# A change to a kernel

A Trainium2 kernel in raw Bass. Each change is traced through the code before it is run; then its result is given, and at the end why.

## The inputs

From the reference program:

~~~python
kernel_name = 'mk_decoder_preln_d1_seqx_r4_4a2bb2'
~~~

The reference program's inputs, by name, type and shape:

~~~text
x: float32 [16, 256, 256]
ctx_1024: float32 [16, 77, 256]
L0_attn_w_cq: float32 [256, 96]
L0_attn_g_qnorm: float32 [96]
L0_attn_w_dq_nope: float32 [96, 512]
L0_attn_w_dq_rope: float32 [96, 1024]
L0_attn_w_ckv: float32 [256, 32]
L0_attn_g_kvnorm: float32 [32]
L0_attn_w_dk_nope: float32 [32, 512]
L0_attn_w_dv: float32 [32, 512]
L0_attn_w_krope: float32 [256, 64]
L0_attn_w_imp: float32 [256, 1]
L0_attn_w_selk: float32 [256, 1536]
L0_attn_w_selv: float32 [256, 512]
L0_attn_w_wink: float32 [256, 1536]
L0_attn_w_winv: float32 [256, 512]
L0_attn_w_gate: float32 [256, 3]
L0_attn_w_proj: float32 [512, 256]
L0_xattn_Wq: float32 [256, 256]
L0_xattn_bq: float32 [256]
L0_xattn_Wk: float32 [256, 256]
L0_xattn_bk: float32 [256]
L0_xattn_Wv: float32 [256, 256]
L0_xattn_bv: float32 [256]
L0_xattn_Wo: float32 [256, 256]
L0_xattn_bo: float32 [256]
L0_ffn_w_gate: float32 [768, 256]
L0_ffn_w_up: float32 [768, 256]
L0_ffn_w_down: float32 [256, 768]
~~~

## The kernel

This version passes the check below. Parts that the changes do not touch are left out, as marked.

~~~python
from contextlib import ExitStack
import numpy as np
import concourse.bass as bass
from concourse import mybir
ALU = mybir.AluOpType
ACT = mybir.ActivationFunctionType
AX = mybir.AxisListType
F32 = mybir.dt.float32
BF16 = mybir.dt.bfloat16
P = 128
B, T, C = 16, 256, 256
TT, CT = T // P, C // P
HEADS, GROUP = 16, 4
GROUPS = HEADS // GROUP
PART = 32
# ... lines 16 to 18 left out
KEEP = 64
# ... lines 20 to 22 left out
XD = C // HEADS
XH = P // XD
INNER = 768
IT = INNER // P
# ... lines 27 to 43 left out
    def __init__(self, sem, per, first=0):
        self.sem, self.per, self.first = sem, per, first
    def wait(self, eng, b, k):
        assert k + self.first > 0
        eng.wait_ge(self.sem, b * self.per + k + self.first)
    def wait_all(self, eng, passes):
        eng.wait_ge(self.sem, passes * self.per + self.first)
def build(nc, io):
    with ExitStack() as outer:
        x1_dram = nc.dram_tensor("x1_scratch", (B, P, TT * C), F32, kind="Internal").ap()
        h_dram = nc.dram_tensor("h_scratch", (B, P, CT * T), F32, kind="Internal").ap()
        x2_dram = nc.dram_tensor("x2_scratch", (B, P, TT * C), F32, kind="Internal").ap()
        u_dram = nc.dram_tensor("u_scratch", (B, P, IT * T), F32, kind="Internal").ap()
        ident = outer.enter_context(nc.sbuf_tensor("ident", [P, P], F32))
        hmax = outer.enter_context(nc.sbuf_tensor("hmax", [P, 1], F32))
        self_attention(nc, io, x1_dram, ident, hmax)
        cross_attention(nc, io, x1_dram, h_dram, x2_dram, ident, hmax)
        feed_forward(nc, io, h_dram, x2_dram, u_dram, ident, hmax)
def self_attention(nc, io, x1_dram, ident, hmax):
    with ExitStack() as ctx:
        def sb(name, shape, dt=F32):
            return ctx.enter_context(nc.sbuf_tensor(name, shape, dt))
        def signal(name, per=1, first=0):
            return Signal(ctx.enter_context(nc.semaphore("s_" + name)), per, first)
        def prime(eng, *signals):
            for s in signals:
                eng.sem_inc(s.sem, s.first)
# ... lines 71 to 80 left out
        w_proj = sb("w_proj", [P, GROUPS, C])
# ... lines 82 to 86 left out
        before = sb("before", [P, TT, T])
# ... lines 88 to 91 left out
        xin = sb("xin", [P, TT, C])
        xres = sb("x_residual", [P, TT, C])
        stats = sb("stats", [P, TT, 6])
        meanvar = sb("meanvar", [P, TT, 2])
        vareps = sb("vareps", [P, TT])
        rstd = sb("rstd", [P, TT])
        xn = sb("xn", [P, TT, C])
        xnT = sb("xnT", [P, CT, T])
# ... lines 100 to 131 left out
        x1 = sb("x1", [P, TT, C])
        ps = ctx.enter_context(nc.psum_tensor("ps", [P, 8, 512], F32))
        flat = ps[:, 0:4, :].rearrange("p a b -> p (a b)")
        b4, b5, bO, bM = ps[:, 4, :], ps[:, 5, :], ps[:, 6, :], ps[:, 7, :]
        loads = [
# ... lines 137 to 141 left out
            (ident, "ident"),
# ... lines 143 to 151 left out
        s_xn = signal("ln_done", 2, first=1)
        s_xnT_ps = signal("xnT_ps", 1)
        s_xnT = signal("xnT", 1)
# ... lines 155 to 182 left out
        s_s = signal("scores", HEADS)
# ... lines 184 to 196 left out
        ahead = {
            4: ([], ["stats"]),
            6: ([], ["norm"]),
            8: (["xnT"], ["lat"]),
# ... lines 201 to 225 left out
        def bank_read(eng, b, step):
            if step == "xnT":
                s_xnT.wait(eng, b, 1)
# ... lines 229 to 255 left out
        def _(sp):
            prime(sp, *s_group, s_out)
            for tile, name in loads:
                src = io[name]
                dims = len(tile.shape)
                dst = tile[:, :] if dims == 2 else tile[:, :, :] if dims == 3 else tile[:, :, :, :]
                sp.dma_start(dst, src).then_inc(s_w.sem, 16)
# ... lines 263 to 272 left out
            def row(b, nxt):
                if nxt:
                    s_xn.wait(sp, b + 1, 0)
# ... lines 276 to 294 left out
        def _(pe):
            prime(pe, s_selT_ps)
            pe.wait_ge(s_w.sem, 16 * len(loads))
            pe.wait_ge(s_init.sem, 5)
            def normed_transposes(b):
                s_xn.wait(pe, b, 2)
                for i in range(TT):
                    for c in range(CT):
                        m = pe.transpose(halves[:, c, i * P:(i + 1) * P], xn[:, i, c * P:(c + 1) * P], ident[:, :])
                m.then_inc(s_xnT_ps.sem, 1)
            def latents(b):
                for i in range(TT):
                    for c in range(CT):
                        m = pe.matmul(bM[:, i * T:i * T + LC], xnT[:, c, i * P:(i + 1) * P], w_lat[:, c, :],
                                      start=(c == 0), stop=(c == CT - 1))
                m.then_inc(s_lat_ps.sem, 1)
            def importance(b):
                for c in range(CT):
                    m = pe.matmul(bM[:, 0:T], w_imp[:, c, :], xnT[:, c, :], start=(c == 0), stop=(c == CT - 1))
# ... lines 314 to 319 left out
            def latent_transposes(b):
                s_nlat.wait(pe, b, 4)
                for i in range(TT):
                    m = pe.transpose(bM[:, i * P:(i + 1) * P], nlat[:, i, :], ident[:, :])
                m.then_inc(s_nT_ps.sem, 1)
            def shared_key(b):
                for part in range(2):
                    for c in range(CT):
                        m = pe.matmul(halves[:, part, :], w_kr[:, c, part * P:(part + 1) * P],
                                      xnT[:, c, :], start=(c == 0), stop=(c == CT - 1))
# ... lines 330 to 336 left out
            def selected(b):
                s_pick.wait(pe, b, 2)
                for c in range(CT):
                    for i in range(TT):
                        m = pe.matmul(bM[:, c * KEEP:(c + 1) * KEEP], xn[:, i, c * P:(c + 1) * P],
                                      pick[:, i, :], start=(i == 0), stop=(i == TT - 1))
                m.then_inc(s_selT_ps.sem, 1)
            def head_values(b, k):
                i = k % 2
                if k < 2:
                    for c in range(CT):
                        m = pe.matmul(bM, xnT[:, c, i * P:(i + 1) * P], w_winv[:, c, :], start=(c == 0),
# ... lines 349 to 356 left out
            def task(b, g, n):
                col = lambda part: slice((g * PARTS + part) * P, (g * PARTS + part + 1) * P)
                if n == 0:
                    for part in (1, 2):
                        for c in range(CT):
                            m = pe.matmul(halves[:, part - 1, :], w_win[:, c, col(part)], xnT[:, c, :],
                                          start=(c == 0), stop=(c == CT - 1))
                elif n == 1:
                    pe.matmul(halves[:, 0, :], w_kn[:, g * P:(g + 1) * P], nT[:, :], start=True, stop=True)
                    for c in range(CT):
                        m = pe.matmul(halves[:, 1, :], w_win[:, c, col(0)], xnT[:, c, :],
# ... lines 368 to 378 left out
            makes = {"xnT": normed_transposes, "lat": latents, "srow": importance, "gate": gate_logits,
# ... lines 380 to 394 left out
            def scores(b, h):
# ... lines 396 to 419 left out
            def transposes(b, h):
# ... lines 421 to 427 left out
                for to, at in ((b4[:, 0:P], w0), (b4[:, P:2 * P], w1), (b4[:, 2 * P:3 * P], b0),
                               (b4[:, 3 * P:4 * P], b1), (b5[:, 0:P], w1 + P), (b5[:, P:2 * P], b1 + P)):
                    pe.transpose(to, p[:, at:at + P], ident[:, :])
                pe.transpose(b5[0:KEEP, 2 * P:3 * P], p[:, e0:e0 + KEEP], ident[:, :])
                pe.transpose(b5[0:KEEP, 3 * P:4 * P], p[:, e1:e1 + KEEP], ident[:, :]).then_inc(s_pt_ps.sem, 1)
# ... lines 433 to 448 left out
            def projection(b):
                s_o.wait(pe, b, GROUPS)
                for i in range(TT):
                    for g in range(GROUPS):
                        m = pe.matmul(bO[:, i * C:(i + 1) * C], OT[:, g, i * P:(i + 1) * P], w_proj[:, g, :],
                                      start=(g == 0), stop=(g == GROUPS - 1))
                m.then_inc(s_proj.sem, 1)
            def row(b, nxt):
                before = (b, (1, 3))
                for h in range(SLOTS):
                    before = make(steps(b, h, 0, nxt), before)
                    if h < HEADS:
                        scores(b, h)
# ... lines 462 to 472 left out
        def _(act):
            act.wait_ge(s_w.sem, 16 * len(loads))
            act.wait_ge(s_init.sem, 5)
            def copy(out, src, sig, scale=1.0):
                act.activation(out, src, ACT.Copy, scale=scale).then_inc(sig.sem, 1)
            def nope_copies(b, g, n):
                s_task_ps.wait(act, b, 4 * g + n + 1)
                gg = g % 2
                if n == 1:
                    s_group[gg].wait(act, b, GDMA * (g // 2))
                    act.activation(st[:, gg, 0, BC0:BC0 + T], halves[:, 0, :], ACT.Copy)
                    copy(st[:, gg, 0, WC0:WC0 + T], halves[:, 1, :], s_copy)
                if n == 3:
                    copy(st[:, gg, 0, QC:QC + T], halves[:, 0, :], s_copy, scale=DK ** -0.5)
                    copy(st[:, gg, 0, SC0:SC0 + KEEP], bM[:, T:T + KEEP], s_copy)
            def take(todo):
                for b, step in todo:
                    if step == "xnT":
                        s_xnT_ps.wait(act, b, 1)
                        copy(xnT[:, :, :].rearrange("p a b -> p (a b)"), bM, s_xnT)
                    elif step == "lat":
                        s_lat_ps.wait(act, b, 1)
                        copy(lat[:, :, :], halves[:, :, 0:LC], s_lat)
# ... lines 496 to 502 left out
                    elif step == "selT":
                        s_selT_ps.wait(act, b, 1)
                        copy(selT[:, :, :].rearrange("p a b -> p (a b)"), bM[:, 0:CT * KEEP], s_selT)
                    elif step in ("value0", "value1", "value2", "value3", "value4"):
                        k = int(step[5:])
                        s_v_ps.wait(act, b, k + 1)
                        rows = KEEP if k == 4 else P
                        copy(V[0:rows, k, :], bM[0:rows, :], s_v)
                    elif isinstance(step, tuple) and step[1] in (1, 3):
                        nope_copies(b, *step)
            def exps(b, h):
# ... lines 514 to 526 left out
            def evacuate(b, h):
                s_pt_ps.wait(act, b, h + 1)
                act.activation(PT[:, h % GROUP, 2 * T:3 * T], b5[:, 0:T], ACT.Copy)
                copy(PT[0:KEEP, h % GROUP, 3 * T:4 * T], b5[0:KEEP, T:2 * T], s_ptb)
            def row(b, nxt):
                for h in range(SLOTS):
                    take(steps(b, h, 0, nxt))
                    take(steps(b, h, 1, nxt))
                    if h < HEADS:
                        exps(b, h)
                    if values_due(h) is not None:
                        s_o_ps.wait(act, b, values_due(h) + 1)
                        copy(OT[:, values_due(h), :], bO[:, 0:T], s_o)
# ... lines 540 to 546 left out
        def _(pool):
            prime(pool, s_rot)
# ... lines 549 to 555 left out
            def inverse_root(b, k, out, src, n, ready, done):
                ready.wait(pool, b, k)
                pool.tensor_tensor(out, src, minus_half[:, 0:n], ALU.pow).then_inc(done.sem, 1)
# ... lines 559 to 562 left out
            def take(todo):
                for b, step in todo:
                    if step == "stats":
                        inverse_root(b, 1, rstd[:, :], vareps[:, :], TT, s_ve, s_rstd)
                    elif step == "ms":
                        inverse_root(b, 4, rlat[:, :, :].rearrange("p a b -> p (a b)"),
# ... lines 569 to 580 left out
            def scale(b, h):
                s_coef.wait(pool, b, h + 1)
                pool.tensor_tensor(held[:, 1 + h % 2:2 + h % 2], minus_half[:, 0:1], minus_half[:, 1:2], ALU.add)
                for i in (1, 0):
                    for a in (WIN, BASE, SEL):
# ... lines 586 to 588 left out
                        pool.tensor_scalar(p, p, coef[:, h % 2, c:c + 1], 1.0, ALU.mult, ALU.mult)\
# ... lines 590 to 601 left out
        def _(dve):
            prime(dve, s_x1, s_xn)
# ... lines 604 to 607 left out
            def statistics(b):
# ... lines 609 to 613 left out
                for i in range(TT):
                    dve.bn_aggr(meanvar[:, i, :], stats[:, i, :]).then_inc(s_mv.sem, 1)
                s_mv.wait(dve, b, 2)
                dve.tensor_scalar(vareps[:, :], meanvar[:, :, 1], LN_EPS, None, ALU.add).then_inc(s_ve.sem, 1)
            def norm(b):
                s_rstd.wait(dve, b, 1)
                s_selT_ps.wait(dve, b, 0)
                for i in range(TT):
                    dve.tensor_scalar(xn[:, i, :], xin[:, i, :], meanvar[:, i, 0:1], rstd[:, i:i + 1],
                                      ALU.subtract, ALU.mult).then_inc(s_xn.sem, 1)
            def mean_squares(b):
                s_lat.wait(dve, b, 1)
                s_rot.wait(dve, b, 0)
                for k, (i, n, a, z) in enumerate(latent_parts):
                    if k:
                        s_ms.wait(dve, b, k)
                    dve.tensor_tensor_reduce(sq[:, 0, 0:z - a], lat[:, i, a:z], lat[:, i, a:z],
                                             1.0 / (z - a), RMS_EPS, ALU.mult, ALU.add,
                                             ms[:, i, n:n + 1]).then_inc(s_ms.sem, 1)
            def normed_latents(b):
                s_rlat.wait(dve, b, 1)
                for i, n, a, z in latent_parts:
                    dve.tensor_scalar(nlat[:, i, a:z], lat[:, i, a:z], rlat[:, i, n:n + 1], None,
                                      ALU.mult).then_inc(s_nlat.sem, 1)
            def own_importance(b):
                s_srow.wait(dve, b, 1)
                for i in range(TT):
                    dve.tensor_tensor_reduce(junk[:, i, 0:P], srow[:, i * P:(i + 1) * P], ident[:, :], 1.0,
                                             0.0, ALU.mult, ALU.add, scol[:, i:i + 1]).then_inc(s_rankop.sem, 1)
            def ties(b):
# ... lines 644 to 647 left out
                for i in range(TT):
                    s_rankop.wait(dve, b, 3 + i)
                    dve.tensor_tensor_reduce(junk[:, i, :], junk[:, i, :], before[:, i, :], 1.0, 0.0,
                                             ALU.mult, ALU.add, tie[:, i:i + 1]).then_inc(s_rankop.sem, 1)
            def larger(b):
# ... lines 653 to 656 left out
                for i in range(TT):
                    s_rankop.wait(dve, b, 7 + i)
                    dve.tensor_reduce(cnt[:, i:i + 1], junk[:, i, :], AX.X, ALU.add)\
# ... lines 660 to 664 left out
            def pick_columns(b):
# ... lines 666 to 668 left out
                for i in range(TT):
                    dve.tensor_scalar(pick[:, i, :], iota64[:, :], rank[:, i:i + 1], chosen[:, i:i + 1],
                                      ALU.is_equal, ALU.mult).then_inc(s_pick.sem, 1)
            def products(b, k, src, table, width, scale=None):
# ... lines 673 to 676 left out
                dve.scalar_tensor_tensor(rot1[:, :, 0:width], src, one, cos, ALU.mult, ALU.mult)
                dve.scalar_tensor_tensor(rot2[:, 0, 0:width], src[:, 1, :], -one, sin, ALU.mult, ALU.mult)
                dve.scalar_tensor_tensor(rot2[:, 1, 0:width], src[:, 0, :], one, sin, ALU.mult, ALU.mult)\
# ... lines 680 to 690 left out
            takes = {"stats": statistics, "norm": norm, "ms": mean_squares, "nlat": normed_latents,
                     "scol": own_importance, "ties": ties, "larger": larger, "rank": pick_columns}
            def take(todo):
                for b, step in todo:
# ... lines 695 to 699 left out
                    elif step == "gate":
                        s_gate_ps.wait(dve, b, 1)
                        dve.tensor_reduce(gmax[:, :], bM[:, 0:3], AX.X, ALU.max, negate=True)\
                            .then_inc(s_gmax.sem, 1)
                    elif step == "gate_done":
# ... lines 705 to 707 left out
                        dve.tensor_scalar(gate[:, :], gexp[:, :], ginv[:, 0:1], None, ALU.mult)\
# ... lines 709 to 714 left out
            def maxima(b, h):
# ... lines 716 to 721 left out
                dve.tensor_reduce(m[:, 0:2], both(S1, T, T + KEEP), AX.X, ALU.max, negate=True)\
                    .then_inc(s_max.sem, 1)
                dve.tensor_reduce(m[:, 3:5], both(S0, P, P + KEEP), AX.X, ALU.max, negate=True)\
                    .then_inc(s_max.sem, 1)
                sel = S[:, S1 + T:S0 + P + KEEP].rearrange("p (a k) -> p a k", k=KEEP)
                dve.tensor_reduce(m[:, 2:6:3], sel[:, 0:8:7, :], AX.X, ALU.max, negate=True)\
                    .then_inc(s_max.sem, 1)
            def coefficients(b, h):
# ... lines 730 to 735 left out
                s_rinv.wait(dve, b, h + 1)
                dve.tensor_tensor(coef[:, h % 2, :].rearrange("p (a k) -> p a k", a=2),
                                  rinv[:, h % 2, :].rearrange("p (a k) -> p a k", a=2),
                                  gate[:, :].unsqueeze(1).to_broadcast([P, 2, 3]), ALU.mult)\
                    .then_inc(s_coef.sem, 1)
            def evacuate(b, h):
                s_pt_ps.wait(dve, b, h + 1)
                dve.tensor_copy(PT[:, h % GROUP, 0:2 * T], b4).then_inc(s_pta.sem, 1)
            def row(b, nxt):
                for h in range(SLOTS):
                    take(steps(b, h, 0, nxt))
                    if h < HEADS:
                        maxima(b, h)
                    take(steps(b, h, 1, nxt))
                    if 1 <= h <= HEADS:
                        coefficients(b, h - 1)
                    if LAG <= h < HEADS + LAG:
                        evacuate(b, h - LAG)
                s_proj.wait(dve, b, 1)
                s_xres.wait(dve, b, 16)
                s_out.wait(dve, b, 0)
                dve.tensor_tensor(x1[:, :, :].rearrange("p a b -> p (a b)"), bO,
                                  xres[:, :, :].rearrange("p a b -> p (a b)"), ALU.add).then_inc(s_x1.sem, 1)
            take([(0, s) for s in first_row])
            with dve.Fori(0, B - 1) as b:
                row(b, True)
            row(B - 1, False)
def cross_attention(nc, io, x1_dram, h_dram, x2_dram, ident, hmax):
    with ExitStack() as ctx:
        def sb(name, shape, dt=F32):
            return ctx.enter_context(nc.sbuf_tensor(name, shape, dt))
        def two(name, shape):
            return [sb(name + "_%d" % r, shape) for r in range(2)]
        def signals(name, per=1, first=0):
            return [Signal(ctx.enter_context(nc.semaphore("s_%s_%d" % (name, r))), per, first)
                    for r in range(2)]
        def prime(eng, *pairs):
            for pair in pairs:
                for s in pair:
                    eng.sem_inc(s.sem, s.first)
        w_x = sb("w_x", [P, 4, CT, C])
        own16 = sb("own16", [P, XH])
        xb = sb("xb", [P, 2, CT])
        xrow = sb("xrow", [P, 2, C])
        minus_half = sb("minus_half2", [P, TT])
        x1 = two("x1", [P, TT, C])
        x1b = two("x1b", [P, TT, C])
        ctxT = two("ctxT", [P, CT, CTX])
        stats = two("stats2", [P, 2, TT, 6])
        meanvar = two("meanvar2", [P, 2, TT, 2])
# ... lines 786 to 792 stand in the diff
        Vz = two("Vz", [CTX, HEADS // 2, 2, 2, XD])
        q2 = two("q2", [P, CT, T])
        nmax2 = two("nmax2", [P, HEADS])
        P2 = two("P2", [P, TT, HEADS, CTX])
        rs2 = two("rs2", [P, TT, HEADS])
        ri2 = two("ri2", [P, TT, HEADS])
        PT2 = two("PT2", [P, HEADS, T])
        O2T = two("O2T", [P, CT, T])
        x2 = two("x2", [P, TT, C])
        hT = two("hT", [P, CT, T])
        hm = two("hm", [P, 1])
        ps = ctx.enter_context(nc.psum_tensor("ps_x", [P, 8, 512], F32))
        bank = lambda r, n: ps[:, 4 * r + n, :]
        loads = [(w_x, "w_x"), (own16, "own16"), (xb, "xb"), (xrow, "xrow")]
        s_w = ctx.enter_context(nc.semaphore("s_x_weights"))
        s_init = ctx.enter_context(nc.semaphore("s_x_init"))
# ... lines 809 to 835 stand in the diff
        s_hmax = Signal(ctx.enter_context(nc.semaphore("s_h_running_max")), 2, first=1)
        s_out = signals("x_stored", 32, first=1)
        PAIRS = B // 2
        STAGES = 10
        def rows(eng, early, first, second):
            def period(old, new, nxt):
                for k in range(STAGES):
                    for row, stages in ((old, second), (new, first), (nxt, early)):
                        if row:
                            for step in stages.get(k, []):
                                step(*row)
            period(None, None, (0, 0))
            period(None, (0, 0), (0, 1))
            with eng.Fori(0, PAIRS - 1) as b:
                period((b, 0), (b, 1), (b + 1, 0))
                period((b, 1), (b + 1, 0), (b + 1, 1))
            period((PAIRS - 1, 0), (PAIRS - 1, 1), None)
            period((PAIRS - 1, 1), None, None)
        def tile(step, i):
            return lambda b, r: step(b, r, i)
        block = ctx.enter_context(nc.Block())
        @block.sync
        def _(sp):
            prime(sp, s_out)
            for tile, name in loads:
                dims = len(tile.shape)
                dst = tile[:, :] if dims == 2 else tile[:, :, :] if dims == 3 else tile[:, :, :, :]
                sp.dma_start(dst, io[name]).then_inc(s_w, 16)
            def load(b, r):
                s_x1b[r].wait(sp, b, 0)
# ... lines 866 to 879 stand in the diff
                load(0, r)
            with sp.Fori(0, PAIRS - 1) as b:
                for r in range(2):
                    load(b + 1, r)
                    store(b, r)
            for r in range(2):
                store(PAIRS - 1, r)
            for r in range(2):
# ... lines 888 to 894 stand in the diff
                s_t2[r].wait(pe, b, 0)
                for f in range(CT):
# ... lines 897 to 920 stand in the diff
                        m = pe.matmul(bank(r, 3)[:, f * T:(f + 1) * T], w_x[:, 0, c, f * P:(f + 1) * P],
                                      xnT[r][:, c, :], start=(c == 0), stop=(c == CT - 1))
# ... lines 923 to 933 stand in the diff
                                      Kbd[r][:, f, 4 * n:4 * n + 4, :].rearrange("p a b -> p (a b)"),
                                      start=True, stop=True)
# ... lines 936 to 942 stand in the diff
                        s_t2[r].wait(pe, b, k - 1)
                    for m4 in range(4):
                        m = pe.transpose(bank(r, n % 2)[0:CTX, m4 * P:(m4 + 1) * P],
                                         P2[r][:, i, 4 * n + m4, :], ident[:, :])
                    m.then_inc(s_t2_ps[r].sem, 1)
            def values(b, r):
                s_t2[r].wait(pe, b, 8)
                for w in range(2):
                    for pair in range(HEADS // 2):
                        j, f = pair % 4, pair // 4
                        m = pe.matmul(bank(r, 2)[32 * j:32 * (j + 1), f * T:(f + 1) * T],
                                      Vz[r][:, pair, w, :, :].rearrange("p a b -> p (a b)"),
                                      PT2[r][0:CTX, 2 * pair + w, :], start=(w == 0 and f == 0), stop=(w == 1),
                                      skip_group_check=True)
                m.then_inc(s_o2_ps[r].sem, 1)
            def output(b, r):
                s_o2[r].wait(pe, b, 1)
                for i in range(TT):
                    for f in range(CT):
# ... lines 962 to 983 stand in the diff
                for n in range(4):
                    s_t2_ps[r].wait(act, b, 4 * i + n + 1)
                    copy(PT2[r][0:CTX, 4 * n:4 * n + 4, i * P:(i + 1) * P],
                         bank(r, n % 2)[0:CTX, :].rearrange("p (h t) -> p h t", h=4), s_t2[r])
# ... lines 988 to 995 stand in the diff
            prime(pool, s_x1b)
            for r in range(2):
                pool.memset(Vz[r][:, :, :, :, :], 0.0).then_inc(s_init, 1)
            pool.memset(minus_half[:, :], -0.5).then_inc(s_init, 1)
            pool.wait_ge(s_w, 16 * len(loads))
            pool.wait_ge(s_init, 3)
            def inverse_root(b, r, k):
                s_ln[k][r].wait(pool, b, 5)
                pool.tensor_tensor(rstd[r][:, k, :], vareps[r][:, k, :], minus_half[:, :], ALU.pow)\
                    .then_inc(s_rstd[k][r].sem, 1)
# ... lines 1006 to 1017 stand in the diff
                m.then_inc(s_kbd[r].sem, 1)
            def normalise(b, r, i):
                s_r2[r].wait(pool, b, 2 * i + 2)
# ... lines 1021 to 1027 stand in the diff
        def _(dve):
            prime(dve, s_x2)
            dve.sem_inc(s_hmax.sem, s_hmax.first)
            dve.wait_ge(s_w, 16 * len(loads))
            dve.wait_ge(s_init, 3)
            def statistics(b, r, k):
                src = (x2 if k else x1)[r]
                (s_x2 if k else s_in)[r].wait(dve, b, 1 if k else 32)
                for i in range(TT):
                    dve.bn_stats(stats[r][:, k, i, :], src[:, i, :]).then_inc(s_ln[k][r].sem, 1)
                s_ln[k][r].wait(dve, b, 2)
                dve.tensor_copy(held[r][:, 0:1], stats[r][:, k, 0, 0:1])
                for i in range(TT):
                    dve.bn_aggr(meanvar[r][:, k, i, :], stats[r][:, k, i, :]).then_inc(s_ln[k][r].sem, 1)
                s_ln[k][r].wait(dve, b, 4)
                dve.tensor_scalar(vareps[r][:, k, :], meanvar[r][:, k, :, 1], LN_EPS, None, ALU.add)\
                    .then_inc(s_ln[k][r].sem, 1)
# ... lines 1045 to 1070 stand in the diff
                    m = dve.tensor_scalar(q2[r][:, f, :], bank(r, 3)[:, f * T:(f + 1) * T], xb[:, 0, f:f + 1],
                                          XD ** -0.5, ALU.add, ALU.mult)
                m.then_inc(s_q2[r].sem, 1)
            def shift(b, r, i):
# ... lines 1075 to 1082 stand in the diff
            def sums(b, r, i):
                s_e2[r].wait(dve, b, i + 1)
                dve.tensor_reduce(rs2[r][:, i, :], P2[r][:, i, :, :], AX.X, ALU.add).then_inc(s_r2[r].sem, 1)
                s_r2[r].wait(dve, b, 2 * i + 1)
                dve.reciprocal(ri2[r][:, i, :], rs2[r][:, i, :]).then_inc(s_r2[r].sem, 1)
            def residual(b, r):
                s_y2_ps[r].wait(dve, b, 1)
                s_x1b[r].wait(dve, b, 1)
                s_out[r].wait(dve, b, 0)
                dve.tensor_tensor(x2[r][:, :, :].rearrange("p a b -> p (a b)"), bank(r, 3),
# ... lines 1093 to 1106 stand in the diff
    with ExitStack() as ctx:
        def sb(name, shape, dt=F32):
            return ctx.enter_context(nc.sbuf_tensor(name, shape, dt))
        def signal(name, per=1, first=0):
            return Signal(ctx.enter_context(nc.semaphore("s_" + name)), per, first)
        def prime(eng, *signals):
            for s in signals:
                eng.sem_inc(s.sem, s.first)
        NB = INNER * C // P // BLK
        WC = INNER * C // P
        G = sb("G", [P, B, IT * T])
        wT = [sb("wgT", [P, CT, INNER]), sb("wuT", [P, CT, INNER]), sb("wdT", [P, IT, C])]
        wn = sb("wn", [P, WC])
        wq = sb("wq", [P, WC])
        wmax = sb("wmax", [P, NB])
        wscale = sb("wscale", [P, NB])
        winv = sb("winv", [P, NB])
        hin = sb("hin", [P, 2, CT * T])
        hq = sb("hq", [P, 2, CT * T])
        ubuf = sb("ubuf", [P, 2, IT * T])
        t1 = sb("t1", [P, IT * T])
        t2 = sb("t2", [P, IT * T])
        t3 = sb("t3", [P, IT * T])
        am = sb("am", [P, IT, 2])
        amc = sb("amc", [P, 2])
        held = sb("held3", [P, 1])
        run = sb("run", [P, 4])
        tot = sb("tot", [P, 5])
        sc = sb("sc", [P, 5])
        raw = sb("raw", [P, 5])
        inv = sb("inv", [P, 5])
        tmp = sb("tmp", [P, 5])
        xres = sb("xres", [P, 2, TT * C])
        yout = sb("yout", [P, 2, TT * C])
        ps = ctx.enter_context(nc.psum_tensor("ps2", [P, 8, 512], F32))
        GATE, UP, PROD, OUTQ, INP = range(5)
        s_wn = signal("w_loaded", 0)
        s_wop = signal("w_ops", 0)
        s_wt_ps = signal("wT_ps", 0)
        s_wt = signal("wT", 0)
        s_tot = signal("total_max", 0)
        s_sc = signal("scale_ops", 0)
        s_zero = signal("zeroed", 0)
        s_h = signal("h_loaded", 32)
        s_hr = signal("h_raised", 2, first=1)
        s_hq = signal("h_quantised", 2, first=1)
        s_gu_ps = signal("gu_ps", 2 * IT, first=1)
        s_gu = signal("gu_copied", 2 * IT, first=1)
        s_gum = signal("gu_max", 2 * IT, first=1)
        s_amc = signal("a_block_max", 2)
# ... lines 1157 to 1185 left out
        def _(sp):
            prime(sp, s_ust, s_yst)
# ... lines 1188 to 1229 left out
        def _(pe):
            prime(pe, s_gu_ps, s_y_ps)
            for n in range(3):
                pe.wait_ge(s_wop.sem, 8 * (n + 1))
                rows, cols = ((IT, CT), (IT, CT), (CT, IT))[n]
                w = wq[:, :].rearrange("p (r c) -> p r c", r=rows)
                order = [(r, c) for c in range(cols) for r in range(rows)]
                for k, (r, c) in enumerate(order):
# ... lines 1238 to 1240 left out
                    m = pe.transpose(ps[:, (q // 4) % 2, (q % 4) * P:(q % 4 + 1) * P],
                                     w[:, r, c * P:(c + 1) * P], ident[:, :])
# ... lines 1243 to 1262 left out
            with pe.Fori(0, B // 2) as bb:
                for k in range(2):
                    s_oq.wait(pe, bb, k + 1)
                    for i in range(TT):
# ... lines 1267 to 1269 left out
                        for it in range(IT):
                            m = pe.matmul(ps[:, n, 0:C], (t2, t3)[k][:, it * T + i * P:it * T + (i + 1) * P],
                                          wT[2][:, it, :], start=(it == 0), stop=(it == IT - 1))
                        m.then_inc(s_y_ps.sem, 1)
        def raised(act, out, src, stage, sig):
            act.activation(out, src, ACT.Copy, scale=inv[:, stage:stage + 1], bias=MAGIC).then_inc(sig.sem, 1)
        @block.scalar
        def _(act):
            prime(act, s_gu, s_hr, s_ur)
# ... lines 1279 to 1319 left out
        def _(dve):
            prime(dve, s_gp, s_gum, s_hq, s_op, s_y)
            for n in range(3):
# ... lines 1323 to 1329 left out
                op(dve.tensor_reduce(wmax[:, :], wb, AX.X, ALU.max, apply_absolute_value=True))
                dve.wait_ge(s_wop.sem, k + 1)
                op(dve.tensor_scalar(wscale[:, :], wmax[:, :], 1.0 / 7.0, 1e-12, ALU.mult, ALU.max))
# ... lines 1333 to 1336 left out
                op(dve.tensor_tensor(qb, wb, bc(winv), ALU.mult))
# ... lines 1338 to 1340 left out
                op(dve.tensor_scalar(wq[:, :], wq[:, :], MAGIC, 7.0, ALU.subtract, ALU.min))
# ... lines 1342 to 1344 left out
                op(dve.tensor_tensor(qb, qb, bc(wscale), ALU.mult))
            def scales(first, stage, unit):
# ... lines 1347 to 1349 left out
                if unit is None:
                    dve.tensor_scalar(m, t, 1.0, None, ALU.mult).then_inc(s_sc.sem, 1)
                else:
                    dve.tensor_scalar(m, t, unit, None, ALU.mult).then_inc(s_sc.sem, 1)
                dve.wait_ge(s_sc.sem, n + 1)
                dve.tensor_scalar(s, m, 1.0 / QMAX, 1e-12, ALU.mult, ALU.max).then_inc(s_sc.sem, 1)
# ... lines 1356 to 1358 left out
                if unit is None:
                    dve.tensor_scalar(v, v, 1.0, None, ALU.mult).then_inc(s_sc.sem, 1)
                else:
                    dve.tensor_scalar(v, v, unit, None, ALU.mult).then_inc(s_sc.sem, 1)
# ... lines 1363 to 1367 left out
            with dve.Fori(0, B // 2) as bb:
                for k in range(2):
                    s_hr.wait(dve, bb, k + 1)
                    s_gu_ps.wait(dve, bb, 0)
                    dve.tensor_scalar(hq[:, k, :], t1[:, k * CT * T:(k + 1) * CT * T], MAGIC, QMAX,
                                      ALU.subtract, ALU.min).then_inc(s_hq.sem, 1)
                for k in range(2):
                    if k:
                        s_amc.wait(dve, bb, k)
                    for it in range(IT):
# ... lines 1378 to 1380 left out
                        dve.tensor_reduce(am[:, it, :], ps[:, n_ % 6, :].rearrange("p (a t) -> p a t", a=2),
                                          AX.X, ALU.max, apply_absolute_value=True).then_inc(s_gum.sem, 1)
                    s_gum.wait(dve, bb, (k + 1) * IT)
                    dve.tensor_reduce(amc[:, :], am[:, :, :].rearrange("p i a -> p a i"), AX.X, ALU.max)\
# ... lines 1385 to 1392 left out
            with dve.Fori(0, B) as c:
                s_gr.wait(dve, c, 1)
                dve.tensor_scalar(t1[:, :], t1[:, :], MAGIC, QMAX, ALU.subtract, ALU.min).then_inc(s_gq.sem, 1)
                s_sr.wait(dve, c, 1)
                dve.tensor_scalar(t2[:, :], t2[:, :], MAGIC, 65535.0, ALU.subtract, ALU.min)\
                    .then_inc(s_sqz.sem, 1)
                s_sqz.wait(dve, c, 1)
                dve.tensor_tensor(at_block(c), t1[:, :], t2[:, :], ALU.mult).then_inc(s_gp.sem, 1)
                s_gp.wait(dve, c, 1)
                dve.tensor_copy(held[:, :], run[:, 0:1])
                dve.tensor_reduce(amc[:, 0:1], at_block(c), AX.X, ALU.max, apply_absolute_value=True)\
# ... lines 1404 to 1409 left out
            dve.tensor_scalar(raw[:, PROD:PROD + 1], sc[:, GATE:GATE + 1], 1.0 / 65536.0, None, ALU.mult)\
# ... lines 1411 to 1414 left out
            dve.tensor_scalar(raw[:, OUTQ:OUTQ + 1], sc[:, PROD:PROD + 1], sc[:, UP:UP + 1], None, ALU.mult)\
                .then_inc(s_sc.sem, 1)
            with dve.Fori(0, B) as c:
                s_ur.wait(dve, c, 1)
                dve.tensor_scalar(t1[:, :], t1[:, :], MAGIC, QMAX, ALU.subtract, ALU.min).then_inc(s_uq.sem, 1)
                s_pr.wait(dve, c, 1)
                dve.tensor_scalar(t2[:, :], t2[:, :], MAGIC, QMAX, ALU.subtract, ALU.min).then_inc(s_pq.sem, 1)
                s_uq.wait(dve, c, 1)
                s_pq.wait(dve, c, 1)
                dve.tensor_tensor(at_block(c), t1[:, :], t2[:, :], ALU.mult).then_inc(s_op.sem, 1)
                s_op.wait(dve, c, 1)
                dve.tensor_copy(held[:, :], run[:, 0:1])
                dve.tensor_reduce(amc[:, 0:1], at_block(c), AX.X, ALU.max, apply_absolute_value=True)\
# ... lines 1428 to 1436 left out
            dve.tensor_scalar(tmp[:, 0:2], sc[:, 0:2], 1.0, None, ALU.mult).then_inc(s_sc.sem, 1)
            dve.tensor_scalar(tmp[:, 2:4], sc[:, 0:2], 1.0, None, ALU.mult).then_inc(s_sc.sem, 1)
            with dve.Fori(0, B // 2) as bb:
                for k in range(2):
                    s_or.wait(dve, bb, k + 1)
                    t = (t2, t3)[k]
                    dve.tensor_scalar(t[:, :], t[:, :], MAGIC, QMAX, ALU.subtract, ALU.min)\
# ... lines 1444 to 1446 left out
                for k in range(2):
                    for i in range(TT):
                        s_y_ps.wait(dve, bb, 2 * k + i + 1)
                        dve.scalar_tensor_tensor(yout[:, k, i * C:(i + 1) * C], ps[:, 2 * k + i, 0:C],
                                                 sc[:, OUTQ:OUTQ + 1], xres[:, k, i * C:(i + 1) * C],
                                                 ALU.mult, ALU.add).then_inc(s_y.sem, 1)
def _layouts(i):
    f = np.float32
    def rows(w):
        return w.reshape(w.shape[0] // P, P, -1).transpose(1, 0, 2)
# ... lines 1457 to 1462 left out
        both = np.concatenate([nope.reshape(n, HEADS, 1, PART), rope.reshape(n, HEADS, 2, PART)], axis=2)
# ... lines 1464 to 1479 left out
    return {
        "x": a["x"],
        "ctxT": a["ctx_1024"].transpose(0, 2, 1),
        "w_lat": rows(np.concatenate([att("w_cq"), att("w_ckv"), att("w_gate")[:, GATE_ORDER]], axis=1)),
        "w_imp": rows(np.tile(att("w_imp"), (1, P))),
        "w_win": rows(split(att("w_wink"))),
        "w_sel": rows(split(att("w_selk"))),
        "w_winv": rows(att("w_winv")),
        "w_selv": rows(att("w_selv")),
# ... lines 1489 to 1491 left out
        "w_kr": rows(np.concatenate([np.tile(kr[:, :PART], (1, GROUP)), np.tile(kr[:, PART:], (1, GROUP))], 1)),
        "w_proj": rows(att("w_proj")),
        "w_x": np.stack([rows(xat(n).T) for n in ("Wq", "Wk", "Wv", "Wo")], axis=1),
# ... lines 1495 to 1506 left out
        "ident": np.eye(P, dtype=f),
        "ffn_gate": rows(a["L0_ffn_w_gate"]).reshape(P, -1),
        "ffn_up": rows(a["L0_ffn_w_up"]).reshape(P, -1),
        "ffn_down": rows(a["L0_ffn_w_down"]).reshape(P, -1),
    }
def kernel(**inputs):
# ... lines 1513 to 1516 left out
    io = {k[3:]: nc.dram_tensor(k, v.shape, mybir.dt.from_np(v.dtype), kind="ExternalInput").ap()
          for k, v in arrays.items()}
    io["out"] = nc.dram_tensor("out", (B, T, C), F32, kind="ExternalOutput").ap()
# ... lines 1520 to 1522 left out
~~~

## The check

Each version is built for the chip and then run in the instruction-level simulator with its race detector on. The run must end, and the outputs must be finite and agree with the reference within bounds. A version can fail by a data race, a semaphore race, a deadlock, NaN or inf, wrong values, a read of memory that it has not written, or a refusal by the build. The simulator fills memory that was never written with NaN and refuses most reads of bytes that still belong to an earlier tile.

## Change 1, to the kernel above

~~~diff
--- before.py
+++ after.py
@@ -786,7 +786,7 @@
         vareps = two("vareps2", [P, 2, TT])
         rstd = two("rstd2", [P, 2, TT])
         held = two("held2", [P, 1])
-        xn = two("xn2", [P, TT, C])
+        xn = two("xn2", [P, 2, TT, C])
         xnT = two("xnT2", [P, CT, T])
         kT2 = two("kT2", [P, CT, CTX])
         Kbd = two("Kbd", [P, CT, XH, CTX])
@@ -809,27 +809,24 @@
         s_in = signals("x1_loaded", 32)
         s_ln = [signals("x_ln_ops_1", 5), signals("x_ln_ops_2", 5)]
         s_rstd = [signals("x_rstd_1", 1), signals("x_rstd_2", 1)]
-        s_xn = signals("x_normed", 4)
+        s_xn = [signals("x_normed_1", 2), signals("x_normed_2", 2)]
         s_x1b = signals("x1_biased", 1, first=1)
-        s_k2_ps = signals("xk_ps", 1)
-        s_v2_ps = signals("xv_ps", 1, first=1)
-        s_k2 = signals("xk", 1)
+        s_kv_ps = signals("xkv_ps", 2, first=1)
+        s_kv = signals("xkv", 2)
         s_kbd = signals("xk_blocks", 1)
-        s_v2 = signals("xv", 1)
-        s_xnT_ps = signals("xT_ps", 2, first=1)
-        s_xnT = signals("xT", 2, first=1)
+        s_xnT_ps = [signals("xT_ps_1", 1, first=1), signals("xT_ps_2", 1, first=1)]
+        s_xnT = [signals("xT_1", 1), signals("xT_2", 1, first=1)]
         s_q2_ps = signals("xq_ps", 1)
         s_q2 = signals("xq", 1)
         s_s2 = signals("xscores", 2)
-        s_m2 = signals("xmax", 2)
-        s_sub2 = signals("xshifted", 2)
+        s_sub2 = signals("xshifted", 4)
         s_e2 = signals("xexp", 2)
         s_r2 = signals("xsum", 4)
         s_n2 = signals("xprobs", 2)
         s_t2_ps = signals("xprobsT_ps", 8)
         s_t2 = signals("xprobsT", 8, first=1)
         s_o2_ps = signals("xheads_ps", 1)
-        s_o2 = signals("xheads_out", 1)
+        s_o2 = signals("xheads_out", 1, first=1)
         s_y2_ps = signals("xproj_ps", 1)
         s_x2 = signals("x2", 1, first=1)
         s_hm = signals("h_max", 1)
@@ -866,14 +863,14 @@
                 sp.dma_start(x1[r][:, :, :].rearrange("p a b -> p (a b)"),
                              x1_dram[bass.ds(2 * b + r, 1)].rearrange("o p c -> p (o c)"))\
                     .then_inc(s_in[r].sem, 16)
-                s_v2_ps[r].wait(sp, b, 0)
+                s_kv_ps[r].wait(sp, b, 0)
                 sp.dma_start(ctxT[r][:, :, :], io["ctxT"][bass.ds(2 * b + r, 1)].rearrange(
                     "o (i p) c -> p (o i) c", p=P)).then_inc(s_in[r].sem, 16)
             def store(b, r):
                 s_x2[r].wait(sp, b, 1)
                 sp.dma_start(x2_dram[bass.ds(2 * b + r, 1)].rearrange("o p c -> p (o c)"),
                              x2[r][:, :, :].rearrange("p a b -> p (a b)")).then_inc(s_out[r].sem, 16)
-                s_xnT[r].wait(sp, b, 2)
+                s_xnT[1][r].wait(sp, b, 1)
                 sp.dma_start(h_dram[bass.ds(2 * b + r, 1)].rearrange("o p c -> p (o c)"),
                              hT[r][:, :, :].rearrange("p a b -> p (a b)")).then_inc(s_out[r].sem, 16)
             for r in range(2):
@@ -888,7 +885,7 @@
                 s_out[r].wait_all(sp, PAIRS)
         @block.tensor
         def _(pe):
-            prime(pe, s_v2_ps, s_xnT_ps)
+            prime(pe, s_kv_ps, *s_xnT_ps)
             pe.wait_ge(s_w, 16 * len(loads))
             def context(b, r):
                 s_in[r].wait(pe, b, 32)
@@ -897,24 +894,22 @@
                     for c in range(CT):
                         m = pe.matmul(bank(r, 0)[:, f * P:f * P + CTX], w_x[:, 1, c, f * P:(f + 1) * P],
                                       ctxT[r][:, c, :], start=(c == 0), stop=(c == CT - 1))
-                m.then_inc(s_k2_ps[r].sem, 1)
+                m.then_inc(s_kv_ps[r].sem, 1)
                 for c in range(CT):
                     m = pe.matmul(bank(r, 1)[0:CTX, 0:C], ctxT[r][:, c, :], w_x[:, 2, c, :],
                                   start=(c == 0), stop=(c == CT - 1))
-                m.then_inc(s_v2_ps[r].sem, 1)
+                m.then_inc(s_kv_ps[r].sem, 1)
             def transposes(b, r, k):
-                s_xn[r].wait(pe, b, 2 * k + 2)
-                if k:
-                    s_o2[r].wait(pe, b, 1)
-                else:
-                    s_xnT[r].wait(pe, b, 0)
+                s_xn[k][r].wait(pe, b, 2)
+                if k == 0:
+                    s_o2[r].wait(pe, b, 0)
                 for i in range(TT):
                     for c in range(CT):
                         m = pe.transpose(bank(r, 2)[:, c * T + i * P:c * T + (i + 1) * P],
-                                         xn[r][:, i, c * P:(c + 1) * P], ident[:, :])
-                m.then_inc(s_xnT_ps[r].sem, 1)
+                                         xn[r][:, k, i, c * P:(c + 1) * P], ident[:, :])
+                m.then_inc(s_xnT_ps[k][r].sem, 1)
             def queries(b, r):
-                s_xnT[r].wait(pe, b, 1)
+                s_xnT[0][r].wait(pe, b, 1)
                 s_x2[r].wait(pe, b, 0)
                 for f in range(CT):
                     for c in range(CT):
@@ -923,11 +918,12 @@
                 m.then_inc(s_q2_ps[r].sem, 1)
             def scores(b, r, i):
                 if i:
-                    s_sub2[r].wait(pe, b, i)
+                    s_sub2[r].wait(pe, b, 2 * i)
                 else:
                     s_q2[r].wait(pe, b, 1)
                     s_kbd[r].wait(pe, b, 1)
-                    s_v2[r].wait(pe, b, 1)
+                    s_kv[r].wait(pe, b, 2)
+                    s_xnT[1][r].wait(pe, b, 0)
                 for f in range(CT):
                     for n in range(2):
                         m = pe.matmul(bank(r, 2 * f + n)[:, 0:4 * CTX], q2[r][:, f, i * P:(i + 1) * P],
@@ -936,7 +932,7 @@
                 m.then_inc(s_s2[r].sem, 1)
             def probs_transposes(b, r, i):
                 s_n2[r].wait(pe, b, i + 1)
-                s_sub2[r].wait(pe, b, 2)
+                s_sub2[r].wait(pe, b, 4)
                 for n in range(4):
                     k = 4 * i + n
                     if k >= 2:
@@ -962,22 +958,22 @@
                         m = pe.matmul(bank(r, 3)[:, i * C:(i + 1) * C], O2T[r][:, f, i * P:(i + 1) * P],
                                       w_x[:, 3, f, :], start=(f == 0), stop=(f == CT - 1))
                 m.then_inc(s_y2_ps[r].sem, 1)
-            rows(pe, {8: [context]},
-                 {0: [tile(transposes, 0)], 1: [queries], 2: [tile(scores, 0)], 4: [tile(scores, 1)]},
+            rows(pe, {6: [context], 7: [tile(transposes, 0)], 8: [queries]},
+                 {0: [tile(scores, 0)], 4: [tile(scores, 1)]},
                  {3: [tile(probs_transposes, 0)], 5: [tile(probs_transposes, 1)], 6: [values], 7: [output],
                   9: [tile(transposes, 1)]})
         @block.scalar
         def _(act):
-            prime(act, s_xnT, s_t2)
+            prime(act, s_t2, s_o2, s_xnT[1])
             def copy(out, src, sig):
                 act.activation(out, src, ACT.Copy).then_inc(sig.sem, 1)
             def normed(b, r, k):
-                s_xnT_ps[r].wait(act, b, k + 1)
+                s_xnT_ps[k][r].wait(act, b, 1)
                 if k:
                     s_out[r].wait(act, b, 0)
-                copy((hT if k else xnT)[r][:, :, :].rearrange("p a b -> p (a b)"), bank(r, 2), s_xnT[r])
+                copy((hT if k else xnT)[r][:, :, :].rearrange("p a b -> p (a b)"), bank(r, 2), s_xnT[k][r])
             def exps(b, r, i):
-                s_sub2[r].wait(act, b, i + 1)
+                s_sub2[r].wait(act, b, 2 * i + 2)
                 p = P2[r][:, i, :, :].rearrange("p h k -> p (h k)")
                 act.activation(p, p, ACT.Exp).then_inc(s_e2[r].sem, 1)
             def evacuate(b, r, i):
@@ -988,8 +984,8 @@
             def heads_out(b, r):
                 s_o2_ps[r].wait(act, b, 1)
                 copy(O2T[r][:, :, :].rearrange("p a b -> p (a b)"), bank(r, 2), s_o2[r])
-            rows(act, {},
-                 {0: [tile(normed, 0)], 3: [tile(exps, 0)], 5: [tile(exps, 1)]},
+            rows(act, {7: [tile(normed, 0)]},
+                 {3: [tile(exps, 0)], 5: [tile(exps, 1)]},
                  {3: [tile(evacuate, 0)], 5: [tile(evacuate, 1)], 6: [heads_out], 9: [tile(normed, 1)]})
         @block.gpsimd
         def _(pool):
@@ -1006,12 +1002,12 @@
             def biased(b, r):
                 s_in[r].wait(pool, b, 32)
                 s_x2[r].wait(pool, b, 0)
-                s_xn[r].wait(pool, b, 2)
+                s_xn[0][r].wait(pool, b, 2)
                 pool.tensor_tensor(x1b[r][:, :, :], x1[r][:, :, :],
                                    xrow[:, 1:2, :].to_broadcast([P, TT, C]), ALU.add)\
                     .then_inc(s_x1b[r].sem, 1)
             def blocks(b, r):
-                s_k2[r].wait(pool, b, 1)
+                s_kv[r].wait(pool, b, 1)
                 for f in range(CT):
                     m = pool.tensor_tensor(Kbd[r][:, f, :, :], kT2[r][:, f:f + 1, :].to_broadcast([P, XH, CTX]),
                                            own16[:, :].unsqueeze(2).to_broadcast([P, XH, CTX]), ALU.mult)
@@ -1021,7 +1017,7 @@
                 pool.tensor_tensor(P2[r][:, i, :, :], P2[r][:, i, :, :],
                                    ri2[r][:, i, :].unsqueeze(2).to_broadcast([P, HEADS, CTX]), ALU.mult)\
                     .then_inc(s_n2[r].sem, 1)
-            rows(pool, {4: [tile(inverse_root, 0)], 8: [blocks]},
+            rows(pool, {4: [tile(inverse_root, 0)], 6: [blocks]},
                  {3: [biased]},
                  {1: [tile(normalise, 0)], 2: [tile(normalise, 1)], 7: [tile(inverse_root, 1)]})
         @block.vector
@@ -1045,26 +1041,23 @@
             def norm(b, r, k):
                 src = (x2 if k else x1)[r]
                 s_rstd[k][r].wait(dve, b, 1)
-                if k:
-                    s_xnT_ps[r].wait(dve, b, 1)
-                else:
-                    s_xnT_ps[r].wait(dve, b, 0)
-                for i in range(TT):
-                    dve.tensor_scalar(xn[r][:, i, :], src[:, i, :], meanvar[r][:, k, i, 0:1], rstd[r][:, k, i:i + 1],
-                                      ALU.subtract, ALU.mult).then_inc(s_xn[r].sem, 1)
+                s_xnT_ps[k][r].wait(dve, b, 0)
+                for i in range(TT):
+                    dve.tensor_scalar(xn[r][:, k, i, :], src[:, i, :], meanvar[r][:, k, i, 0:1], rstd[r][:, k, i:i + 1],
+                                      ALU.subtract, ALU.mult).then_inc(s_xn[k][r].sem, 1)
             def context(b, r):
-                s_k2_ps[r].wait(dve, b, 1)
+                s_kv_ps[r].wait(dve, b, 1)
                 for f in range(CT):
                     m = dve.tensor_scalar(kT2[r][:, f, :], bank(r, 0)[:, f * P:f * P + CTX], xb[:, 1, f:f + 1],
                                           None, ALU.add)
-                m.then_inc(s_k2[r].sem, 1)
-                s_v2_ps[r].wait(dve, b, 1)
+                m.then_inc(s_kv[r].sem, 1)
+                s_kv_ps[r].wait(dve, b, 2)
                 for w in range(2):
                     m = dve.tensor_tensor(
                         Vz[r][:, :, w, w, :],
                         bank(r, 1)[0:CTX, 0:C].rearrange("p (a w d) -> p a w d", w=2, d=XD)[:, :, w, :],
                         xrow[0:CTX, 0, :].rearrange("p (a w d) -> p a w d", w=2, d=XD)[:, :, w, :], ALU.add)
-                m.then_inc(s_v2[r].sem, 1)
+                m.then_inc(s_kv[r].sem, 1)
             def queries(b, r):
                 s_q2_ps[r].wait(dve, b, 1)
                 for f in range(CT):
@@ -1075,8 +1068,8 @@
                 s_s2[r].wait(dve, b, i + 1)
                 S = ps[:, 4 * r:4 * r + 4, 0:4 * CTX].rearrange("p f (h k) -> p f h k", k=CTX)
                 dve.tensor_reduce(nmax2[r][:, :].rearrange("p (f h) -> p f h", f=4), S, AX.X, ALU.max,
-                                  negate=True).then_inc(s_m2[r].sem, 1)
-                s_m2[r].wait(dve, b, i + 1)
+                                  negate=True).then_inc(s_sub2[r].sem, 1)
+                s_sub2[r].wait(dve, b, 2 * i + 1)
                 dve.tensor_tensor(P2[r][:, i, :, :].rearrange("p (f h) k -> p f h k", f=4), S,
                                   nmax2[r][:, :].rearrange("p (f h) -> p f h", f=4).unsqueeze(3)
                                   .to_broadcast([P, 4, 4, CTX]), ALU.add).then_inc(s_sub2[r].sem, 1)
@@ -1093,14 +1086,14 @@
                                   x1b[r][:, :, :].rearrange("p a b -> p (a b)"), ALU.add)\
                     .then_inc(s_x2[r].sem, 1)
             def largest(b, r):
-                s_xn[r].wait(dve, b, 4)
-                dve.tensor_reduce(hm[r][:, :], xn[r][:, :, :].rearrange("p a b -> p (a b)"), AX.X, ALU.max,
+                s_xn[1][r].wait(dve, b, 2)
+                dve.tensor_reduce(hm[r][:, :], xn[r][:, 1, :, :].rearrange("p a b -> p (a b)"), AX.X, ALU.max,
                                   apply_absolute_value=True).then_inc(s_hm[r].sem, 1)
                 s_hm[r].wait(dve, b, 1)
                 s_hmax.wait(dve, b, r)
                 dve.tensor_tensor(hmax[:, :], hmax[:, :], hm[r][:, :], ALU.max).then_inc(s_hmax.sem, 1)
-            rows(dve, {4: [tile(statistics, 0)], 8: [context]},
-                 {0: [tile(norm, 0)], 1: [queries], 3: [tile(shift, 0)], 5: [tile(shift, 1)]},
+            rows(dve, {4: [tile(statistics, 0)], 6: [tile(norm, 0), context], 8: [queries]},
+                 {3: [tile(shift, 0)], 5: [tile(shift, 1)]},
                  {1: [tile(sums, 0)], 2: [tile(sums, 1)], 7: [residual, tile(statistics, 1)],
                   9: [tile(norm, 1), largest]})
 def feed_forward(nc, io, h_dram, x2_dram, u_dram, ident, hmax):
~~~

### Trace

1. Hunks, in order.
 - `xn` becomes `[P, 2, TT, C]`, one half for each norm k.
 - Semaphores: `s_xn`, `s_xnT_ps` and `s_xnT` split by k. The K and V signals merge into `s_kv_ps` (per 2, first 1) and `s_kv` (per 2). `s_m2` folds into `s_sub2` (per 4). `s_o2` gets first=1.
 - SP: the ctxT load waits on `s_kv_ps`, and the h store on `s_xnT[1]`.
 - PE: new primes. `transposes` for k=1 loses its `s_o2` wait. `scores` gains `s_xnT[1]`. context moves to early 6, transposes 0 to early 7, queries to early 8.
 - ACT: primes `s_t2`, `s_o2`, `s_xnT[1]`; `normed` 0 moves to early 7.
 - Pool: `biased` waits on `s_xn[0]`; `blocks` waits on `s_kv` and moves to early 6.
 - DVE: `norm` 0 and `context` move to early 6, `queries` to early 8; `shift` and `largest` are rewired.

2. Row geometry. `period(old, new, nxt)` runs, at each stage, `second` on old, `first` on new, then `early` on nxt. In `period((b, 0), (b, 1), (b + 1, 0))`, old and nxt both have r=0, so they share banks 4r to 4r+3. PE order per period: scores 0 (new); probs_transposes 0 (old); scores 1 (new); probs_transposes 1 (old); values (old), context (nxt); output (old), transposes 0 (nxt); queries (nxt); transposes 1 (old).

3. New shapes. `xn[r][:, k, i, :]` is [P, C] and `xn[r][:, 1, :, :]` rearranges to [P, 512], both in SBUF on DVE. The transpose reads [128, 128] from it. Growth is 2048 bytes for each of two tiles. The phase's largest items are P2 and PT2. Since one bank holds `4 * CTX` fp32, CTX is at most 128, so those two come to at most 64 KiB over both r, with Kbd at most 16 KiB. The rest is mostly 2 KiB tiles, far under the roughly 208 KiB usable that the Trainium skill's SBUF page gives. Space closes.

4. Primes and counts. `prime(eng, *pairs)` iterates pairs, so `*s_xnT_ps` gives two pairs and `s_xnT[1]` is one. Every first=1 signal among the changed ones is primed: `s_kv_ps` and `s_xnT_ps` on PE, `s_o2` and `s_xnT[1]` on ACT. The wait value is b*per+k+first. For row b=0, `s_o2.wait(pe, 0, 0)` is 1, from the prime. `s_kv_ps.wait(dve, b, 1)` and `(b, 2)` are 2 and 3 at b=0, and 16 and 17 at b=7; the prime plus two PE increments per row reach them. `s_kv` gives 1 and 2 per row, both from DVE. No changed wait has k+first equal to zero.

5. `s_sub2` per 4. For i=0 the max raises it to 4b+1 and the add to 4b+2; for i=1, 4b+3 and 4b+4. The self-wait `2 * i + 1` gives 1 and 3, `exps` waits 2 and 4, scores 1 waits 2, `probs_transposes` waits 4. The scores banks are therefore read by both DVE instructions before being overwritten. All increments come from DVE in FIFO order, so no wait can be met by a wrong one.

6. Does context(nxt), now at stage 6, overwrite banks 0 and 1 while ACT evacuates old's probabilities? Context still has `s_t2[r].wait(pe, b, 0)`. For (1, 0) that is 8+1=9: the prime and all eight copies of row (0, 0). Closed. The old scores in those banks were read before `s_sub2` reached 4, which `probs_transposes` awaited. The next writer, scores 0 of the same row, waits `s_kv[r].wait(pe, b, 2)`, after DVE has read both banks.

7. Does DVE's earlier `context` overwrite `Vz[r]` while values(old) reads it? Values precedes context in PE order at stage 6. The Trainium skill's TensorE page says matmuls start and complete in program order. The Vz write waits for `s_kv_ps` count 2, incremented after both. Closed. `kT2` is safe because old's `blocks` finished before old's scores through `s_kbd`, and those scores precede context on PE. `Kbd[r]` is rewritten by Pool only after `s_kv` 1, which descends from that same PE context.

8. Bank 2 is the tightest place. values(old) writes it, heads_out reads it, transposes 0 (nxt) writes it, normed 0 (nxt) reads it, transposes 1 (old) writes it, normed 1 reads it, then the next scores write it.
 - transposes 0 of (1, 0) waits `s_o2` ≥ 2, which is the prime and heads_out of (0, 0).
 - transposes 1 of (0, 0) carries no bank wait now. On PE it follows queries of (1, 0), which waits `s_xnT[0][r].wait(pe, b, 1)`, the finished copy of bank 2 into xnT. Closed in a middle period.
 - In the last two periods nxt is None. transposes 1 then follows output of the same row, with `s_o2[r].wait(pe, b, 1)` now b+2, hence after its heads_out. Closed.
 - scores 0 of (1, 0) next period waits `s_xnT[1][r].wait(pe, b, 0)`, value 2: the prime and normed 1 of (0, 0). Closed.

9. Bank 3. output(old) writes, residual reads; queries(nxt) waits `s_x2[r].wait(pe, b, 0)`, which for (1, 0) is 2, the residual of (0, 0) done. DVE queries then reads, and scores wait for `s_q2`. `q2[r]` is rewritten only after PE queries, behind old's scores. Closed.

10. Buffers. norm 0 writes `xn[:, 0]` after `s_xnT_ps[0].wait(dve, b, 0)`, covering the previous row's transposes 0. PE `selected`-style readers do not exist here; the only other readers of xn are transposes 1 and `largest`, on `xn[:, 1]`. The next norm 1 follows `largest` on DVE, behind its `s_hm[r].wait(dve, b, 1)`, and waits for transposes 1 through `s_xnT_ps[1]`. `xnT[r]` is rewritten after `s_xnT_ps[0]`, and old's queries lie earlier on PE. `x1[r]` is reloaded after `biased`, which waits `s_xn[0]` 2, so norm's reads are done. `ctxT[r]` reloads at `s_kv_ps.wait(sp, b, 0)`: for b=1, value 3, both context chains finished. The h store of (b, r) waits b+2 on `s_xnT[1]`, the prime plus that row's copy.

11. Is there a cycle? Stage 6: DVE norm 0 needs Pool's inverse_root 0 from stage 4, whose statistics come from DVE stage 4. DVE context needs PE context, which follows values(old), which needs ACT stage 5 evacuation. ACT evacuates before exps 1, and evacuation needs only PE stage 5. Stage 6 heads_out sits behind exps 1, fed by DVE shift 1 at stage 5, behind statistics. Stage 7: PE output needs heads_out, transposes 0 needs DVE stage 6, residual needs output. Stage 8: PE queries needs ACT stage 7 and residual. Stage 9: norm 1 needs Pool stage 7.

12. Pool's `biased` for new at stage 3 now needs norm 0 from the previous period, already issued. SP runs `load(b + 1, 0)` after `store(b - 1, 1)`, whose copies belong to the previous period's stage 9, before nxt's statistics at stage 4. The first period has only nxt (0, 0): the waits of context, transposes and queries on earlier rows are met by primes, and context's `s_in` wait by load. No cycle.

13. Weighing. No fault was found. The riskiest access is transposes 1 (old) into bank 2 behind normed 0 (nxt), closed by the `s_xnT[0]` wait in queries before it on PE, and by output's `s_o2` wait in the tail. The arithmetic is unchanged. The forecast is a pass.

Verdict before the run: it passes the check (chance of passing: 93 in 100).

### Result

The version passed the check.

## Why change 1 passed

A near version failed with a data race:

~~~text
PsumBankConflict: PSUM bank conflict (core 0): Activation READ(ps_x) and the earlier PE WRITE(ps_x) both use PSUM bank 2, partitions 0-31, and nothing orders them: the earlier instruction is PE instruction #7173 and engine Activation is only synchronized with PE instructions through #7170.
Prior Instruction I-3690 :  PE Matmult out=[dt.float32@ps_x_set+1024:[[4096, 128], [1, 308]]] in=[dt.float32@Kbd_0_set+616:[[1232, 128], [1, 308]], dt.float32@q2_0_set+256:[[512, 128], [1, 128]]] start_tensor_calc=True stop_tensor_calc=True tile_size=(128, 128) tile_position=(0, 0) 
[cut]
~~~

From that version to this one:

~~~diff
--- before.py
+++ after.py
@@ -816,5 +816,5 @@
         s_kbd = signals("xk_blocks", 1)
         s_xnT_ps = [signals("xT_ps_1", 1, first=1), signals("xT_ps_2", 1, first=1)]
-        s_xnT = [signals("xT_1", 1), signals("xT_2", 1)]
+        s_xnT = [signals("xT_1", 1), signals("xT_2", 1, first=1)]
         s_q2_ps = signals("xq_ps", 1)
         s_q2 = signals("xq", 1)
@@ -924,4 +924,5 @@
                     s_kbd[r].wait(pe, b, 1)
                     s_kv[r].wait(pe, b, 2)
+                    s_xnT[1][r].wait(pe, b, 0)
                 for f in range(CT):
                     for n in range(2):
@@ -964,5 +965,5 @@
         @block.scalar
         def _(act):
-            prime(act, s_t2, s_o2)
+            prime(act, s_t2, s_o2, s_xnT[1])
             def copy(out, src, sig):
                 act.activation(out, src, ACT.Copy).then_inc(sig.sem, 1)
~~~

The easiest place to break was bank 2 between rows of one r. At stage 9 `tile(transposes, 1)` fills it and ACT's `normed` copies it to hT. Next on PE is `scores` of the next row with the same r, which writes banks `2 * f + n`, including bank 2.

The old code ordered this through the first transposes of that row, whose `s_xnT[r].wait(pe, b, 0)` covered both copies of the previous row. The change issues those transposes at early stage 7, before the second copy, and removes that wait. Its replacement is `s_xnT[1][r].wait(pe, b, 0)` in `scores`; with `first=1` and ACT's prime, row b waits for b+1, the prime plus b copies.

The near version lacks exactly that wait, the `first=1` and the prime. Its message names a PE write from `Kbd_0_set` and `q2_0_set` at offset 1024, which is bank 2 at 512 per bank, against an Activation read. The reader is not named; likely it is `normed` with k=1. ACT is synchronized through #7170, and #7173 is the third matmul on, fitting `f=1, n=0`.

The deciding rule, in the message and on the skill's PSUM page, is that two engines must not use one bank and quadrant unordered.

On a chip. No chip run of this version is shown, and a pass in the simulator leaves that open.

The trace in hindsight. Step 8 decided it: it walked bank 2 from values to the next scores, leaving DVE's reads of the scores to step 5, and closed the last pair with `s_xnT[1][r].wait(pe, b, 0)`, value 2 for row (1, 0), the very wait the near version lacks. Step 13 ranks `transposes 1 (old)` behind normed 0 as riskiest; no printed run tests that pair's removal. The pass settles the deadlock and space questions of steps 11, 12 and 3 for the build and simulator. The tiles of this phase are all printed, but step 3 bounded `CTX`, whose line is left out, and did not add up the smaller tiles, so its total was partly an estimate.

To carry over. When a software-pipelining change issues a step earlier, find which later accesses its old wait also protected, and check that each PSUM bank's next writer on another engine still waits for the last reader.
